# A change to a kernel

A Trainium2 kernel in raw Bass. Each change is traced through the code before it is run; then its result is given, and at the end why.

## The inputs

From the reference program:

~~~python
kernel_name = 'mk_flamingo_gated_d2_seqx_r8_46d15c'
~~~

The reference program's inputs, by name, type and shape:

~~~text
x: float32 [2, 256, 128]
ctx_1024: float32 [2, 512, 128]
mask_1x1xSxS2_bk0: bool [1, 1, 256, 512]
mask_BxSxS2_bk1: bool [2, 256, 512]
g_xattn: float32 [2]
g_ffn: float32 [2]
L0_xattn_Wq: float32 [128, 128]
L0_xattn_bq: float32 [128]
L0_xattn_Wk: float32 [128, 128]
L0_xattn_bk: float32 [128]
L0_xattn_Wv: float32 [128, 128]
L0_xattn_bv: float32 [128]
L0_xattn_Wo: float32 [128, 128]
L0_xattn_bo: float32 [128]
L0_ffn_weight: float32 [128, 128]
L1_xattn_W_Q: float32 [1024, 128]
L1_xattn_b_Q: float32 [1024]
L1_xattn_W_K: float32 [1024, 128]
L1_xattn_b_K: float32 [1024]
L1_xattn_W_V: float32 [1024, 128]
L1_xattn_b_V: float32 [1024]
L1_xattn_W_out: float32 [128, 1024]
L1_xattn_b_out: float32 [128]
L1_ffn_Wg: float32 [128, 32]
L1_ffn_W1: float32 [32, 128, 64]
L1_ffn_W2: float32 [32, 64, 128]
L1_ffn_W3: float32 [32, 128, 64]
L1_ffn_Ws1: float32 [128, 128]
L1_ffn_Ws2: float32 [128, 128]
L1_ffn_Ws3: float32 [128, 128]
~~~

## The kernel

This version passes the check below. Parts that the changes do not touch are left out, as marked.

~~~python
import concourse.bass as bass
from concourse import mybir
from contextlib import ExitStack
F32 = mybir.dt.float32
F32R = mybir.dt.float32r
BF16 = mybir.dt.bfloat16
U8 = mybir.dt.uint8
ALU = mybir.AluOpType
ACT = mybir.ActivationFunctionType
X = mybir.AxisListType.X
P = 128
B, SQ, SK = 2, 256, 512
TOK = B * SQ
NT = TOK // P
NC = B * SK // P
NQ = SQ // P
NK = SK // P
LN_EPS = 1e-5
COL, NCOLS = {}, 0
for _name, _n in (("bq0", 4), ("bk0", 4), ("bq1", 8), ("bk1", 8), ("gates", 4), ("lo_k", 1), ("lo_q", 1),
                  ("head_row", 4), ("neg_half", 4), ("bv0", 4), ("bv1", 8)):
    COL[_name], NCOLS = slice(NCOLS, NCOLS + _n), NCOLS + _n
FAR = 1.7e38
EXPERTS, HID, TOP = 32, 64, 4
CAP = 4 * TOK * TOP // EXPERTS
PAIRS = EXPERTS // 2
HALVES = PAIRS + 1
LEAD = 6
NS, NP, NCOL = 3, 6, 8
NV = 4
class Block:
    def __init__(self, m, layer, b, g, first):
        self.m, self.layer, self.b, self.g, self.first = m, layer, b, g, first
        self.heads, self.width, self.depth = ((4, 32, 8), (2, 64, 64))[layer]
        self.groups = (4, 8)[layer]
        self.units = self.heads * NQ
        self.end = first + self.units
        last = layer == 1 and b == B - 1 and g == self.groups - 1
        self.mix_at = self.end + (1 if last else (2, 3)[layer])
        self.copy_at = self.mix_at + (2 if layer == 1 and not last else 1)
        self.out_at = self.copy_at + 1
def make_blocks():
    blocks, first = [], 0
    for layer in range(2):
        for b in range(B):
            for g in range((4, 8)[layer]):
                blocks.append(Block(len(blocks), layer, b, g, first))
                first = blocks[-1].end
    return blocks
BLOCKS = make_blocks()
TOTAL = BLOCKS[-1].end
EXPERTS_AT = TOTAL + 2
LN01_AT = 6
Y_DONE = {(k.layer, k.b): k.out_at + 1 for k in BLOCKS if k.g == k.groups - 1}
def make_plan():
    before = [("k", 0), ("ln", 0, 0), ("q", 0), ("v", 0)]
    plan = {}
    ahead = ({"k": 13, "q": 11, "v": 10}, {"k": 11, "q": 9, "v": 4})
    for k in BLOCKS[1:]:
        for name, slots in ahead[k.layer].items():
            plan.setdefault(k.first - slots, []).append((name, k.m))
    plan.setdefault(4, []).append(("turn_fw",))
    plan.setdefault(LN01_AT + 5, []).append(("ln", 0, 1))
    for b in range(B):
        for o, job in ((4, ("ln", 1, b)), (7, ("rotate", b)), (11, ("turn_xq", b)), (13, ("ffn", b)),
                       (17, ("ln", 2, b))):
            plan.setdefault(Y_DONE[0, b] + o, []).append(job)
    after = {}
    for o, name in ((4, "ln"), (6, "logits"), (11, "rank"), (13, "turn_gate")):
        for b in range(B):
            job = (name, 3, b) if name == "ln" else (name, b)
            (after if b else plan).setdefault(Y_DONE[1, b] + o, []).append(job)
    order = before + [j for t in sorted(plan) for j in plan[t]] + [j for o in sorted(after) for j in after[o]]
    number = {j: n for n, j in enumerate(order)}
    last = [j for o in after for j in after[o]]
    place, count = {}, [0, 0]
    for j in order:
        i = 1 if j in last else number[j] % 2
        place[j] = (i, count[i])
        count[i] += 1
    highs, count = {}, 0
    for j in order:
        if j[0] in ("k", "q"):
            count += 1
            highs[j] = count
    return before, plan, after, number, place, highs
BEFORE, PLAN, AFTER, NUMBER, PLACE, HIGHS = make_plan()
MORE_ON_ACT = (36, 46, 48, 68, 70, 78, 80, 102, 110, 112)
SPREAD_STEP = 8
SPREAD_AT = [BLOCKS[12].first + 1 + 4 * i for i in range(EXPERTS // SPREAD_STEP)]
def on_act(u):
    return u % 2 == 1 or u in MORE_ON_ACT
def unit(u):
    k = [k for k in BLOCKS if k.first <= u < k.end][0]
    return (k, *divmod(u - k.first, NQ))
def build(nc, a, out):
    ctx = ExitStack()
    with ctx:
        def sb(name, shape, dt=F32):
            return ctx.enter_context(nc.sbuf_tensor(name, shape, dt))
        def sem(name):
            return ctx.enter_context(nc.semaphore(name))
        bank = [ctx.enter_context(nc.psum_tensor(f"bank{i}", [P, 512], F32)) for i in range(8)]
        score_bank = bank[0:2]
        turn_bank = bank[2:4]
        mix_bank, y_bank = bank[4], bank[7]
        job_banks = bank[5:7]
        u_bank, v_bank, g_bank, moe_bank = bank[0:2], bank[2:4], bank[5], (bank[4], bank[7])
        ident = sb("ident", [P, P])
        had = sb("had", [P, P])
        cols = sb("cols", [P, NCOLS])
        lo_k, lo_q = cols[:, COL["lo_k"]], cols[:, COL["lo_q"]]
        head_row, gates = cols[:, COL["head_row"]], cols[:, COL["gates"]]
        bq0, bk0, bv0, bq1, bk1, bv1 = (cols[:, COL[n]] for n in ("bq0", "bk0", "bv0", "bq1", "bk1", "bv1"))
        neg_half = cols[:, COL["neg_half"]]
        tanh_g = sb("tanh_g", [P, 4])
# ... lines 117 to 125 left out
        tmp = sb("tmp", [P, NQ, P])
        masked = sb("masked", [P, NS, SK])
        probs = sb("probs", [P, NP, SK])
        neg_max = sb("neg_max", [P, NCOL])
        sums = sb("sums", [P, NCOL])
        rsum = sb("rsum", [P, NCOL])
        probsT = sb("probsT", [P, 2, 4, NK, SQ])
        mixT = sb("mixT", [P, 2, SQ])
        val = sb("val", [P, NV, NK, P])
        high_k = sb("high_k", [P, SK], F32R)
        high_q = sb("high_q", [P, SQ], F32R)
        stack_f = sb("stack_f", [P, SQ])
        w0T = sb("w0T", [P, 4, 4, P])
        minus_bq0 = sb("minus_bq0", [P, 4])
        minus_bk0 = sb("minus_bk0", [P, 4])
        bo0 = sb("bo0", [P, P])
        m0_u8 = sb("m0_u8", [P, NQ, SK], U8)
        mask0 = sb("mask0", [P, NQ, SK], BF16)
        k0 = sb("k0", [P, 2, SK], F32R)
        q0 = sb("q0", [P, 2, 4, SQ], F32R)
        w1T = sb("w1T", [P, 8, 4, P])
        bo1 = sb("bo1", [P, P])
        m1_u8 = sb("m1_u8", [P, B, NQ, SK], U8)
        mask1 = sb("mask1", [P, B, NQ, SK], BF16)
        k1_high = sb("k1_high", [P, 2, SK], F32R)
        k1_low = sb("k1_low", [P, 2, SK], F32R)
        q1_split = sb("q1_split", [P, 2, 2, SQ], F32R)
        k1_both = sb("k1_both", [P, 2, 2, SK], F32R)
        q1 = sb("q1", [P, 2, 2, 2, SQ], F32R)
        q1_high, q1_both = q1[:, :, :, 0, :], q1[:, :, :, 1, :]
        fw = sb("fw", [P, P])
        fq = sb("fq", [P, P])
        fs = sb("fs", [P, 2, P])
        fcol = sb("fcol", [P, 4])
        fwT = sb("fwT", [P, P])
        xh = sb("xh", [P, NQ, P])
        xq = sb("xq", [P, NQ, P])
        xqT = sb("xqT", [P, SQ])
        qs = sb("qs", [P, 3, NQ])
        wg = sb("wg", [P, EXPERTS])
        we1 = sb("we1", [P, HALVES, P])
        we3 = sb("we3", [P, HALVES, P])
        we2 = sb("we2", [P, HALVES, P])
        lg = sb("lg", [P, NQ])
        ls = sb("ls", [P, NQ])
        lr = sb("lr", [P, NQ])
        ex = sb("ex", [P, NQ, EXPERTS])
        sc = sb("sc", [P, NQ, EXPERTS])
        top8 = sb("top8", [P, NQ, 8])
        above = sb("above", [P, NQ, EXPERTS])
        equal = sb("equal", [P, NQ, EXPERTS])
        run = sb("run", [P, NQ, EXPERTS])
# ... lines 178 to 194 left out
        warm_ready = sem("warm_ready")
        mask_ready = [sem("mask0_ready"), sem("mask1_ready")]
        tanh_ready = sem("tanh_ready")
        fw_ready = sem("fw_ready")
        dve_step = sem("dve_step")
        var_ready = sem("var_ready")
        rstd_ready = sem("rstd_ready")
        minus_ready = sem("minus_ready")
        xn_ready = sem("xn_ready")
        scored = sem("scored")
        maxed = sem("maxed")
        exped = sem("exped")
        recipped = sem("recipped")
        normed = sem("normed")
        turned = sem("turned")
        copied = [sem("copied0"), sem("copied1")]
        mixed = sem("mixed")
        mix_copied = sem("mix_copied")
        projected_out = sem("projected_out")
        job_done = sem("job_done")
        job_free = [sem("job_free0"), sem("job_free1")]
        half_done = sem("half_done")
        high_ready = sem("high_ready")
        k_stacked = [sem("k_stacked0"), sem("k_stacked1")]
        q_stacked = [sem("q_stacked0"), sem("q_stacked1")]
        q0_ready = sem("q0_ready")
        y_used = sem("y_used")
        xq_ready = sem("xq_ready")
        lmax_ready = sem("lmax_ready")
        sel_ready = sem("sel_ready")
        spread_ready = sem("spread_ready")
        wgt_ready = sem("wgt_ready")
        gate_copied = sem("gate_copied")
        gateT_ready = sem("gateT_ready")
        u_ready = sem("u_ready")
        v_ready = sem("v_ready")
        g_ready = sem("g_ready")
        silu_ready = sem("silu_ready")
        prod_ready = sem("prod_ready")
        hid_ready = sem("hid_ready")
        down_done = sem("down_done")
        stored = sem("stored")
        LN = {(0, 0): 0, (0, 1): 1, (1, 0): 2, (2, 0): 3, (1, 1): 4, (2, 1): 5, (3, 0): 6, (3, 1): 7}
        def ln_tiles(n, b):
            return range(NQ * b, NQ * b + NQ)
        def xn_count(n, b):
            return NQ * (LN[n, b] + 1)
        def freed(job):
            return job_free[PLACE[job][0]], PLACE[job][1] + 1
        block = ctx.enter_context(nc.Block())
        @block.sync
        def _(sp):
            sp.dma_start(x_sb[:, 0:NQ, :], a["x"][:, 0:NQ, :]).then_inc(ld["x0"], 16)
            sp.dma_start(ctxT[:, 0:SK], a["ctxT"][:, 0:SK]).then_inc(ld["ctx0"], 16)
            sp.dma_start(m0_u8[:, :, :], a["mask0"]).then_inc(ld["m0"], 16)
            sp.dma_start(bo0[:, :], a["L0_xattn_bo"].partition_broadcast(P)).then_inc(ld["bo0"], 16)
            sp.dma_start(w0T[:, 1:4, :, :], a["w0T"][:, 1:4, :, :]).then_inc(ld["w0"], 16)
            sp.dma_start(fw[:, :], a["L0_ffn_weight"]).then_inc(ld["fw"], 16)
            sp.dma_start(x_sb[:, NQ:NT, :], a["x"][:, NQ:NT, :]).then_inc(ld["x1"], 16)
            sp.dma_start(ctxT[:, SK:2 * SK], a["ctxT"][:, SK:2 * SK]).then_inc(ld["ctx1"], 16)
            sp.dma_start(had[:, :], a["hadamard"]).then_inc(ld["had"], 16)
            sp.dma_start(m1_u8[:, :, :, :], a["mask1"]).then_inc(ld["m1"], 16)
            sp.dma_start(w1T[:, :, :, :], a["w1T"]).then_inc(ld["w1"], 16)
            sp.dma_start(bo1[:, :], a["L1_xattn_b_out"].partition_broadcast(P)).then_inc(ld["bo1"], 16)
            sp.dma_start(wg[:, :], a["L1_ffn_Wg"]).then_inc(ld["moe"], 16)
            for w, name in ((we1, "we1"), (we3, "we3"), (we2, "we2")):
                sp.dma_start(w[:, :, :], a[name]).then_inc(ld["moe"], 16)
            own = [slice(64 * h, 64 * h + 64) for h in range(2)]
            def stack_k(k):
                i = k.m % 2
                sp.wait_ge(*freed(("k", k.m)))
                sp.wait_ge(scored, BLOCKS[k.m - 2].end)
                for h in range(2):
                    sp.dma_start(k1_both[own[h], i, h, :].bitcast(F32), k1_low[own[h], i, :].bitcast(F32)).then_inc(k_stacked[i], 16)
                    sp.dma_start(k1_both[own[1 - h], i, h, :].bitcast(F32), k1_high[own[h], i, :].bitcast(F32)).then_inc(k_stacked[i], 16)
            def stack_q(k):
                i = k.m % 2
                sp.wait_ge(*freed(("q", k.m)))
                sp.wait_ge(scored, BLOCKS[k.m - 2].end)
                for h in range(2):
                    for copy in range(2):
                        sp.dma_start(q1[own[h], i, h, copy, :].bitcast(F32),
                                     q1_split[own[h], i, 0, :].bitcast(F32)).then_inc(q_stacked[i], 16)
                    sp.dma_start(q1_both[own[1 - h], i, h, :].bitcast(F32),
                                 q1_split[own[h], i, 1, :].bitcast(F32)).then_inc(q_stacked[i], 16)
            for t in sorted(PLAN):
                for j in PLAN[t]:
                    if j[0] in ("k", "q") and BLOCKS[j[1]].layer == 1:
                        (stack_k if j[0] == "k" else stack_q)(BLOCKS[j[1]])
            for b in range(B):
                sp.wait_ge(y_used, 5 + b)
                sp.dma_start(out.rearrange("b (t p) d -> p b t d", p=P)[:, b, :, :],
                             x_sb[:, NQ * b:NQ * b + NQ, :]).then_inc(stored, 16)
            sp.wait_ge(stored, 16 * B)
        @block.gpsimd
        def _(pool):
            late = [0]
            def publish_late(ins):
                late[0] += 1
                ins.then_inc(late_ready, 1)
                pool.wait_ge(late_ready, late[0])
            def rstd_of(n, b):
                pool.wait_ge(var_ready, LN[n, b] + 1)
                ts = ln_tiles(n, b)
                cols = slice(ts[0], ts[-1] + 1)
                pool.tensor_tensor(rstd[:, cols], veps[:, cols], neg_half[:, cols], ALU.pow).then_inc(rstd_ready, 1)
            def norm(u):
                pool.wait_ge(recipped, u + 1)
                p = probs[:, u % NP, :]
                pool.tensor_scalar(p, p, rsum[:, u % NCOL:u % NCOL + 1], 1.0, ALU.mult, ALU.mult).then_inc(normed, 1)
            def q_stack(m):
                pool.wait_ge(*freed(("q", m)))
                if m >= 2:
                    pool.wait_ge(scored, BLOCKS[m - 2].end)
                for j in range(4):
                    pool.tensor_scalar(q0[:, m % 2, j, :], stack_f[:, :], head_row[:, j:j + 1], 1.0,
                                       ALU.mult, ALU.mult).then_inc(q0_ready, 1)
            pool.memset(warm[:, :], 0.0).then_inc(warm_ready, 1)
            publish_late(pool.memset(val[:, :, :, :], 0.0))
            publish_late(pool.memset(q1_high[64:P, :, 0, :].bitcast(F32), 0.0))
            publish_late(pool.memset(q1_high[0:64, :, 1, :].bitcast(F32), 0.0))
            pool.wait_ge(ld["cols"], 16)
            rstd_of(0, 0)
# ... lines 318 to 320 left out
            for t in range(-LEAD, TOTAL):
                if 0 <= t + LEAD - 3 < TOTAL:
                    norm(t + LEAD - 3)
                for job in PLAN.get(t - 1, ()):
                    if job[0] == "q" and BLOCKS[job[1]].layer == 0:
                        q_stack(job[1])
                if t == LN01_AT + 1:
# ... lines 328 to 333 left out
                if t == Y_DONE[1, 0] + 2:
                    rstd_of(3, 0)
                if t >= 12 and t % 2 == 0 and t < 12 + 2 * B * NQ:
                    pool.wait_ge(ld["m1"], 16)
                    b, i = divmod((t - 12) // 2, NQ)
# ... lines 339 to 349 left out
        def _(act):
# ... lines 351 to 353 left out
            def exp(u):
                act.wait_ge(maxed, u + 1)
                if u >= NP:
                    act.wait_ge(turned, u - NP + 1)
                if u >= NCOL:
                    act.wait_ge(recipped, u - NCOL + 1)
                c = u % NCOL
                act.activation(probs[:, u % NP, :], masked[:, u % NS, :], ACT.Exp, scale=-1.0,
                               bias=neg_max[:, c:c + 1], accum_out=sums[:, c:c + 1]).then_inc(exped, 1)
            def copy_turned(u):
                k, h, qt = unit(u)
                act.wait_ge(turned, u + 1)
                if k.m >= 2:
                    act.wait_ge(mixed, k.m - 1)
                act.activation(probsT[:, k.m % 2, h, :, qt * P:qt * P + P],
                               turn_bank[u % 2][:, :].rearrange("p (k q) -> p k q", q=P),
                               ACT.Copy).then_inc(copied[u % 2], 1)
            def mix_copy(k):
                act.wait_ge(mixed, k.m + 1)
                if k.m >= 2:
                    act.wait_ge(projected_out, k.m - 1)
                act.activation(mixT[:, k.m % 2, :], mix_bank[:, 0:SQ], ACT.Identity,
                               bias=(bv0, bv1)[k.layer][:, k.g:k.g + 1]).then_inc(mix_copied, 1)
            def job(j):
                name, n = j[0], NUMBER[j]
                if name in ("v", "ffn", "rank"):
                    return
                job_bank, free = job_banks[PLACE[j][0]], job_free[PLACE[j][0]]
                act.wait_ge(job_done, n + 1)
                if name in ("k", "q"):
                    k = BLOCKS[j[1]]
                    cols = SK if name == "k" else SQ
                    i, row = k.m % 2, slice(k.g, k.g + 1)
                    if k.layer == 0:
                        high, sign, bias = ((high_q, lo_q, minus_bq0), (high_k, lo_k, minus_bk0))[name == "k"]
                        if k.m == 0:
                            act.wait_ge(minus_ready, 2)
                        else:
                            act.wait_ge(*freed((name, k.m - 1)))
                        act.activation(high[:, :], job_bank[:, 0:cols], ACT.Identity, bias=bias[:, row],
                                       scale=sign[:, 0:1]).then_inc(high_ready, 1)
                        return
                    bias = (bq1, bk1)[name == "k"]
                    act.wait_ge(scored, BLOCKS[k.m - 2].end)
                    high = k1_high[:, i, :] if name == "k" else q1_split[:, i, 0, :]
                    act.activation(high, job_bank[:, 0:cols], ACT.Identity, bias=bias[:, row]).then_inc(high_ready, 1)
                elif name == "ln":
                    ts = ln_tiles(*j[1:])
                    act.activation(xnT[:, j[1] % 3, ts[0] * P:(ts[-1] + 1) * P], job_bank[:, 0:len(ts) * P],
                                   ACT.Copy).then_inc(free, 1)
                elif name == "rotate":
                    act.activation(xh[:, :, :].rearrange("p t c -> p (t c)"), job_bank[:, 0:SQ], ACT.Copy).then_inc(free, 1)
                elif name == "turn_fw":
                    act.activation(fwT[:, :], job_bank[:, 0:P], ACT.Copy).then_inc(free, 1)
                elif name == "turn_xq":
                    act.activation(xqT[:, :], job_bank[:, 0:SQ], ACT.Copy).then_inc(free, 1)
                elif name == "logits":
                    act.wait_ge(lmax_ready, j[1] + 1)
                    for t in range(NQ):
                        ins = act.activation(ex[:, t, :], job_bank[:, t * EXPERTS:(t + 1) * EXPERTS], ACT.Exp,
                                             bias=lg[:, t:t + 1], accum_out=ls[:, t:t + 1])
                        ins.then_inc(*((free, 1) if t == NQ - 1 else (half_done, 1)))
                elif name == "turn_gate":
                    act.activation(gate_full[:, :], job_bank[0:2 * EXPERTS, 0:SQ], ACT.Copy).then_inc(gate_copied, 1)
                    act.activation(gate_hi[:, :], job_bank[0:2 * EXPERTS, 0:SQ], ACT.Copy).then_inc(free, 1)
            act.wait_ge(warm_ready, 1)
            act.activation(warm[:, :], warm[:, :], ACT.Exp)
            act.wait_ge(ld["cols"], 16)
# ... lines 422 to 424 left out
            def attend(t):
                for k in BLOCKS:
                    if t == k.copy_at:
                        mix_copy(k)
                for j in PLAN.get(t - 1, ()):
                    job(j)
                if 0 <= t + LEAD - 2 < TOTAL:
                    exp(t + LEAD - 2)
                if 0 <= t - 1 < TOTAL and on_act(t - 1):
                    copy_turned(t - 1)
            for t in range(-LEAD, EXPERTS_AT):
# ... lines 436 to 456 left out
        def _(dve):
            steps = [0]
            def step(ins):
                steps[0] += 1
                ins.then_inc(dve_step, 1)
                dve.wait_ge(dve_step, steps[0])
            def steps_of(instructions):
                for ins in instructions:
                    steps[0] += 1
                    ins.then_inc(dve_step, 1)
                dve.wait_ge(dve_step, steps[0])
            def ln_stats(n, b):
                ts = ln_tiles(n, b)
                steps_of([dve.bn_stats(stats[:, t, :], x_sb[:, t, :]) for t in ts])
                steps_of([dve.bn_aggr(mv[:, t, :], stats[:, t, :]) for t in ts])
                cols = slice(ts[0], ts[-1] + 1)
                dve.tensor_scalar(veps[:, cols], mv[:, cols, 1], LN_EPS, None, ALU.add).then_inc(var_ready, 1)
            def ln_norm(n, b):
                dve.wait_ge(rstd_ready, LN[n, b] + 1)
                for t in ln_tiles(n, b):
                    dve.tensor_scalar(xn[:, t, :], x_sb[:, t, :], mv[:, t, 0:1], rstd[:, t:t + 1],
                                      ALU.subtract, ALU.mult).then_inc(xn_ready, 1)
            def add_y(layer, b, bias, gate):
                x = x_sb[:, NQ * b:NQ * b + NQ, :]
                y = (moe_bank[b][:, 0:SQ] if layer == 2 else y_bank[:, b * SQ:b * SQ + SQ]).rearrange("p (t c) -> p t c", c=P)
                if bias is not None:
                    step(dve.tensor_tensor(tmp[:, :, :], y, bias[:, :].unsqueeze(1).to_broadcast([P, NQ, P]), ALU.add))
                    y = tmp[:, :, :]
                dve.scalar_tensor_tensor(out=x, in0=y, scalar=tanh_g[:, gate:gate + 1], in1=x,
                                         op0=ALU.mult, op1=ALU.add).then_inc(y_used, 1)
                dve.wait_ge(y_used, 2 * layer + b + 1)
            def mask_max(u):
                k, h, qt = unit(u)
                dve.wait_ge(scored, u + 1)
                if u >= NS:
                    dve.wait_ge(exped, u - NS + 1)
                mask = mask0[:, qt, :] if k.layer == 0 else mask1[:, k.b, qt, :]
                c = u % NCOL
                dve.tensor_tensor_reduce(out=masked[:, u % NS, :], in0=score_bank[u % 2][:, :], in1=mask,
                                         scale=-float(k.depth) ** -0.5, scalar=3.0e38, op0=ALU.add, op1=ALU.min,
                                         accum_out=neg_max[:, c:c + 1]).then_inc(maxed, 1)
            def recip(u):
                c = u % NCOL
                dve.wait_ge(exped, u + 1)
                if u >= NCOL:
                    dve.wait_ge(normed, u - NCOL + 1)
                dve.reciprocal(rsum[:, c:c + 1], sums[:, c:c + 1]).then_inc(recipped, 1)
            def copy_turned(u):
                k, h, qt = unit(u)
                dve.wait_ge(turned, u + 1)
                if k.m >= 2:
                    dve.wait_ge(mixed, k.m - 1)
                dve.tensor_copy(probsT[:, k.m % 2, h, :, qt * P:qt * P + P],
                                turn_bank[u % 2][:, :].rearrange("p (k q) -> p k q", q=P)).then_inc(copied[u % 2], 1)
            def job(j):
                name, n = j[0], NUMBER[j]
                job_bank, free = job_banks[PLACE[j][0]], job_free[PLACE[j][0]]
                if name == "v":
                    k = BLOCKS[j[1]]
                    dve.wait_ge(job_done, n + 1)
                    if k.m >= NV:
                        dve.wait_ge(mixed, k.m - NV + 1)
                    if k.layer == 0:
                        dst = val[:, k.m % NV, :, :].rearrange("p k (j c) -> p k j c", c=32)[:, :, :, 0:8]
                        src = job_bank[:, :].rearrange("p (k j c) -> p k j c", j=4, c=32)[:, :, :, 0:8]
                    else:
                        dst = val[:, k.m % NV, :, :]
                        src = job_bank[:, :].rearrange("p (k c) -> p k c", c=P)
                    dve.tensor_copy(dst, src).then_inc(free, 1)
                elif name in ("k", "q"):
                    k = BLOCKS[j[1]]
                    i, row = k.m % 2, slice(k.g, k.g + 1)
                    if k.layer == 0:
                        if name == "k":
                            if k.m >= 2:
                                dve.wait_ge(scored, BLOCKS[k.m - 2].end)
                            dst, high, bias = k0[:, i, :], high_k, bk0
                        else:
                            if k.m >= 1:
                                dve.wait_ge(q0_ready, 4 * k.m)
                            dst, high, bias = stack_f[:, :], high_q, bq0
                        cols = SK if name == "k" else SQ
                        dve.wait_ge(high_ready, HIGHS[j])
                        dve.scalar_tensor_tensor(out=dst, in0=job_bank[:, 0:cols], scalar=bias[:, row],
                                                 in1=high[:, :].bitcast(F32), op0=ALU.add, op1=ALU.add).then_inc(free, 1)
                        return
                    dve.wait_ge(scored, BLOCKS[k.m - 2].end)
                    dve.wait_ge(high_ready, HIGHS[j])
                    if name == "k":
                        low, bank_in, bias, high = k1_low[:, i, :], job_bank[:, :], bk1, k1_high[:, i, :]
                    else:
                        low, bank_in, bias, high = q1_split[:, i, 1, :], job_bank[:, 0:SQ], bq1, q1_split[:, i, 0, :]
                    dve.scalar_tensor_tensor(out=low, in0=bank_in, scalar=bias[:, row], in1=high.bitcast(F32),
                                             op0=ALU.add, op1=ALU.subtract).then_inc(free, 1)
            def quantise(b, part):
                inv = qs[:, 2, :].unsqueeze(2).to_broadcast([P, NQ, P])
                scl = qs[:, 1, :].unsqueeze(2).to_broadcast([P, NQ, P])
                rounder = 1.5 * 2.0 ** 23
                if part == 0:
                    dve.wait_ge(*freed(("rotate", b)))
                    step(dve.tensor_reduce(qs[:, 0, :], xh[:, :, :], X, ALU.max, apply_absolute_value=True))
                    step(dve.tensor_scalar(qs[:, 1, :], qs[:, 0, :], 1e-5, 1.0 / 7.0, ALU.max, ALU.mult))
                    step(dve.reciprocal(qs[:, 2, :], qs[:, 1, :]))
                    step(dve.tensor_tensor(tmp[:, :, :], xh[:, :, :], inv, ALU.mult))
                    step(dve.tensor_scalar(tmp[:, :, :], tmp[:, :, :], rounder, -rounder, ALU.add, ALU.add))
                else:
                    step(dve.tensor_scalar(tmp[:, :, :], tmp[:, :, :], -8.0, 7.0, ALU.max, ALU.min))
                    step(dve.tensor_tensor(tmp[:, :, :], tmp[:, :, :], scl, ALU.mult))
                    step(dve.tensor_tensor(tmp[:, :, :], tmp[:, :, :], xh[:, :, :], ALU.subtract))
                    dve.tensor_tensor(xq[:, :, :], xh[:, :, :], tmp[:, :, :], ALU.add).then_inc(xq_ready, 1)
            def ternary(part):
                if part == 0:
                    dve.wait_ge(ld["fw"], 16)
                    step(dve.tensor_reduce(fcol[:, 0:1], fw[:, :], X, ALU.add, apply_absolute_value=True))
                    step(dve.tensor_scalar(fcol[:, 1:2], fcol[:, 0:1], 1.0 / P, 1e-5, ALU.mult, ALU.max))
                    step(dve.reciprocal(fcol[:, 2:3], fcol[:, 1:2]))
# ... lines 573 to 606 left out
            def router(b, o):
# ... lines 608 to 615 left out
                if o == 7 - b:
                    dve.wait_ge(job_done, NUMBER["logits", b] + 1)
                    job_bank = job_banks[PLACE["logits", b][0]]
                    logits = job_bank[:, 0:NQ * EXPERTS].rearrange("p (t e) -> p t e", e=EXPERTS)
                    dve.tensor_reduce(lg[:, :], logits, X, ALU.max, negate=True).then_inc(lmax_ready, 1)
                if o == 8:
                    dve.wait_ge(late_ready, 7)
# ... lines 623 to 655 left out
            dve.wait_ge(ld["cols"], 16)
            for dst, bias, sign in ((minus_bk0, bk0, lo_k), (minus_bq0, bq0, lo_q)):
                dve.tensor_scalar(dst[:, :], bias[:, :], sign[:, 0:1], None, ALU.mult).then_inc(minus_ready, 1)
            dve.wait_ge(ld["x0"], 16)
            ln_stats(0, 0)
# ... lines 661 to 665 left out
            for t in range(-LEAD, EXPERTS_AT):
# ... lines 667 to 672 left out
                for j in PLAN.get(t - 1, ()):
                    job(j)
                if 0 <= t - 1 < TOTAL and not on_act(t - 1):
                    copy_turned(t - 1)
                if t in (-4, -3, -2):
# ... lines 678 to 686 left out
            for b in range(B):
                for p in range(HALVES):
# ... lines 689 to 694 left out
                    if p < PAIRS:
# ... lines 696 to 698 left out
                        dve.tensor_tensor(hidT[:, i, :], g_bank[:, 0:SQ], prod[:, i, :], ALU.mult).then_inc(hid_ready, 1)
                    else:
                        dve.tensor_tensor(hidT[:, i, :], v_bank[i][:, 0:SQ], silu[:, i, :], ALU.mult).then_inc(hid_ready, 1)
                    if b == 0:
# ... lines 703 to 706 left out
        def _(pe):
            def turn_tiles(dst, tiles, rows=P):
                for t, src in enumerate(tiles):
                    ins = pe.transpose(dst[0:rows, t * P:t * P + P], src, ident[:, :])
                return ins
            def job(j):
                name, (i, before) = j[0], PLACE[j]
# ... lines 714 to 716 left out
                if name in ("k", "q", "v"):
                    k = BLOCKS[j[1]]
                    wT = (w0T, w1T)[k.layer][:, k.g, :, :]
                    if k.b == 0:
                        pe.wait_ge(ld["w1" if k.layer else "w0" if k.g else "w00"], 16)
                    if name != "q":
                        pe.wait_ge(ld[f"ctx{k.b}"], 16)
                    if name == "q":
                        pe.wait_ge(*freed(("ln", 2 * k.layer, k.b)))
                        ins = pe.matmul(job_bank[:, 0:SQ], wT[:, 0, :], xnT[:, 2 * k.layer, k.b * SQ:k.b * SQ + SQ],
                                        start=True, stop=True)
                    elif name == "k":
                        ins = pe.matmul(job_bank[:, :], wT[:, 1, :], ctxT[:, k.b * SK:k.b * SK + SK], start=True, stop=True)
                    else:
                        for i in range(NK):
                            c = (k.b * NK + i) * P
                            ins = pe.matmul(job_bank[:, i * P:i * P + P], ctxT[:, c:c + P], wT[:, 2, :], start=True, stop=True)
                elif name == "ln":
                    pe.wait_ge(xn_ready, xn_count(*j[1:]))
                    ins = turn_tiles(job_bank, [xn[:, t, :] for t in ln_tiles(*j[1:])])
                elif name == "rotate":
# ... lines 738 to 740 left out
                    for t in range(NQ):
                        c = b * SQ + t * P
                        ins = pe.matmul(job_bank[:, t * P:t * P + P], xnT[:, 1, c:c + P], had[:, :], start=True, stop=True)
                elif name == "turn_xq":
                    pe.wait_ge(xq_ready, j[1] + 1)
# ... lines 746 to 749 left out
                elif name == "ffn":
                    pe.wait_ge(*freed(("turn_fw",)))
                    pe.wait_ge(*freed(("turn_xq", j[1])))
                    for t in range(NQ):
                        ins = pe.matmul(job_bank[:, t * P:t * P + P], xqT[:, t * P:t * P + P], fwT[:, :], start=True, stop=True)
                elif name == "logits":
                    pe.wait_ge(ld["moe"], 16 * 4)
                    pe.wait_ge(*freed(("ln", 3, j[1])))
                    for t in range(NQ):
                        c = j[1] * SQ + t * P
                        ins = pe.matmul(job_bank[:, t * EXPERTS:(t + 1) * EXPERTS], xnT[:, 0, c:c + P], wg[:, :],
                                        start=True, stop=True)
                elif name == "rank":
                    pe.wait_ge(sel_ready, j[1] + 1)
                    for i in range(NQ):
                        t = j[1] * NQ + i
                        for s in range(t + 1):
                            ins = pe.matmul(job_bank[:, i * EXPERTS:(i + 1) * EXPERTS],
                                            (before_b if s == t else ones_b)[:, :], sel_b[:, s, :],
                                            start=(s == 0), stop=(s == t))
                else:
                    pe.wait_ge(wgt_ready, 2 * j[1] + 2)
                    ins = turn_tiles(job_bank, [wgt[:, t, :, :].rearrange("p a e -> p (a e)") for t in range(NQ)],
                                     rows=2 * EXPERTS)
                ins.then_inc(job_done, 1)
            def scores(u):
                k, h, qt = unit(u)
                dst = score_bank[u % 2][:, :]
                i, q = k.m % 2, slice(qt * P, qt * P + P)
                pe.wait_ge(*freed(("k", k.m)))
                if u >= 2:
                    pe.wait_ge(maxed, u - 1)
                if k.layer == 0:
                    pe.wait_ge(q0_ready, 4 * k.m + h + 1)
                    pe.matmul(dst, q0[:, i, h, q], k0[:, i, :], start=True, stop=True).then_inc(scored, 1)
                else:
                    pe.wait_ge(late_ready, 3)
                    pe.wait_ge(k_stacked[i], 64 * ((k.m - 8) // 2 + 1))
                    pe.wait_ge(q_stacked[i], 96 * ((k.m - 8) // 2 + 1))
                    pe.matmul(dst, q1_high[:, i, h, q], k1_high[:, i, :], start=True, stop=False)
                    pe.matmul(dst, q1_both[:, i, h, q], k1_both[:, i, h, :], start=False, stop=True).then_inc(scored, 1)
            def turn(u):
                pe.wait_ge(normed, u + 1)
                if u >= 2:
                    pe.wait_ge(copied[u % 2], u // 2)
                turn_tiles(turn_bank[u % 2], [probs[:, u % NP, i * P:i * P + P] for i in range(NK)]).then_inc(turned, 1)
            def mix(k):
                for i in range(2):
                    pe.wait_ge(copied[i], k.end // 2)
                pe.wait_ge(*freed(("v", k.m)))
                if k.m >= 1:
                    pe.wait_ge(mix_copied, k.m)
                w = k.width
                for i in range(NK):
                    for h in range(k.heads):
                        ins = pe.matmul(mix_bank[w * h:w * h + w, 0:SQ], val[:, k.m % NV, i, w * h:w * h + w],
                                        probsT[:, k.m % 2, h, i, :], start=(i == 0), stop=(i == NK - 1))
                ins.then_inc(mixed, 1)
            def project_out(k):
                pe.wait_ge(mix_copied, k.m + 1)
                if k.g == 0 and (k.layer or k.b):
                    pe.wait_ge(y_used, 2 * k.layer + k.b)
                for t in range(NQ):
                    c = k.b * SQ + t * P
                    ins = pe.matmul(y_bank[:, c:c + P], mixT[:, k.m % 2, t * P:t * P + P],
                                    (w0T, w1T)[k.layer][:, k.g, 3, :], start=(k.g == 0 and t == 0),
                                    stop=(k.g == k.groups - 1), skip_group_check=True)
                ins.then_inc(projected_out, 1)
            for j in BEFORE:
# ... lines 819 to 821 left out
            def attend(t):
                if 0 <= t + LEAD < TOTAL:
                    scores(t + LEAD)
                for j in PLAN.get(t, ()):
                    job(j)
                for k in BLOCKS:
                    if t == k.mix_at:
                        mix(k)
                    if t == k.out_at:
                        project_out(k)
                if 0 <= t < TOTAL:
                    turn(t)
            for t in range(-LEAD, EXPERTS_AT):
                attend(t)
            def down(n):
                b, p = divmod(n, HALVES)
                pe.wait_ge(hid_ready, n + 1)
                for t in range(NQ):
                    ins = pe.matmul(moe_bank[b][:, t * P:t * P + P], hidT[:, n % 2, t * P:t * P + P], we2[:, p, :],
                                    start=(p == 0 and t == 0), stop=(p == PAIRS), skip_group_check=True)
                ins.then_inc(down_done, 1)
            pe.wait_ge(maxed, TOTAL)
# ... lines 844 to 846 left out
            for b in range(B):
                xT = xnT[:, 0, b * SQ:b * SQ + SQ]
                for p in range(HALVES):
# ... lines 850 to 855 left out
                    if n >= 2:
                        pe.wait_ge(silu_ready, n - 1)
                    pe.matmul(u_bank[i][:, 0:SQ], we1[:, p, :], xT, start=True, stop=True).then_inc(u_ready, 1)
                    if n >= 2:
                        pe.wait_ge(hid_ready, n - 1)
                    pe.matmul(v_bank[i][:, 0:SQ], we3[:, p, :], xT, start=True, stop=True).then_inc(v_ready, 1)
                    if p < PAIRS:
                        if p == 0:
# ... lines 864 to 866 left out
                        pe.matmul(g_bank[:, 0:SQ], spread[:, 2 * p:2 * p + 2, :].rearrange("p e h -> p (e h)"),
                                  gateT[:, b * SQ:b * SQ + SQ], start=True, stop=True).then_inc(g_ready, 1)
                    if n >= 1:
                        down(n - 1)
# ... lines 871 to 874 left out
def lay_out(inputs, np):
    f = {n: np.asarray(v) for n, v in inputs.items()}
    new = {}
    new["x"] = f["x"].reshape(NT, P, P).transpose(1, 0, 2)
    new["ctxT"] = f["ctx_1024"].reshape(B * SK, P).T
    new["mask0"] = f["mask_1x1xSxS2_bk0"].reshape(NQ, P, SK).transpose(1, 0, 2)
    new["mask1"] = f["mask_BxSxS2_bk1"].reshape(B, NQ, P, SK).transpose(2, 0, 1, 3)
    w0T = np.zeros((P, 4, 4, P), np.float32)
    for i, n in enumerate(("L0_xattn_Wq", "L0_xattn_Wk")):
        w = f[n].reshape(4, 32, P).transpose(2, 0, 1)
        w0T[:, :, i, :] = np.tile(w, (1, 1, 4))
# ... lines 886 to 899 left out
    for n, w in (("bq0", "L0_xattn_bq"), ("bk0", "L0_xattn_bk")):
        cols[:, COL[n]] = np.tile(f[w].reshape(4, 32).T, (4, 1))
    for n, w in (("bq1", "L1_xattn_b_Q"), ("bk1", "L1_xattn_b_K")):
        cols[:, COL[n]] = f[w].reshape(8, P).T
    cols.reshape(4, 32, NCOLS)[:, 0:8, COL["bv0"]] = f["L0_xattn_bv"].reshape(4, 4, 8).transpose(1, 2, 0)
# ... lines 905 to 917 left out
    for n in ("L0_xattn_bo", "L0_ffn_weight", "L1_xattn_b_out", "L1_ffn_Wg"):
        new[n] = f[n]
    return new
def kernel(**inputs):
    import numpy as _np
    import concourse.bacc as _bacc
    from concourse import mybir as _mybir
    from concourse.bass_utils import run_bass_kernel_spmd as _run
    nc = _bacc.Bacc("TRN2", target_bir_lowering=False, num_devices=1)
    arrays, args = {}, {}
    def give(name, array):
        arrays[f"in_{name}"] = array
        args[name] = nc.dram_tensor(f"in_{name}", array.shape, _mybir.dt.from_np(array.dtype), kind="ExternalInput").ap()
    for name, array in lay_out(inputs, _np).items():
        give(name, _np.ascontiguousarray(array))
    out = nc.dram_tensor("out_0", (2, 256, 128), _mybir.dt.float32, kind="ExternalOutput").ap()
    build(nc, args, out)
    r = _run(nc, [arrays], core_ids=[0])
    return r.results[0]["out_0"]
~~~

## The check

Each version is built for the chip and then run in the instruction-level simulator with its race detector on. The run must end, and the outputs must be finite and agree with the reference within bounds. A version can fail by a data race, a semaphore race, a deadlock, NaN or inf, wrong values, a read of memory that it has not written, or a refusal by the build. The simulator fills memory that was never written with NaN and refuses most reads of bytes that still belong to an earlier tile.

## Change 1, to the kernel above

~~~diff
--- before.py
+++ after.py
@@ -28,6 +28,7 @@
 LEAD = 6
 NS, NP, NCOL = 3, 6, 8
 NV = 4
+NKQ = 3
 class Block:
     def __init__(self, m, layer, b, g, first):
         self.m, self.layer, self.b, self.g, self.first = m, layer, b, g, first
@@ -55,7 +56,7 @@
 def make_plan():
     before = [("k", 0), ("ln", 0, 0), ("q", 0), ("v", 0)]
     plan = {}
-    ahead = ({"k": 13, "q": 11, "v": 10}, {"k": 11, "q": 9, "v": 4})
+    ahead = ({"k": 13, "q": 11, "v": 10}, {"k": 13, "q": 11, "v": 4})
     for k in BLOCKS[1:]:
         for name, slots in ahead[k.layer].items():
             plan.setdefault(k.first - slots, []).append((name, k.m))
@@ -90,6 +91,8 @@
 SPREAD_AT = [BLOCKS[12].first + 1 + 4 * i for i in range(EXPERTS // SPREAD_STEP)]
 def on_act(u):
     return u % 2 == 1 or u in MORE_ON_ACT
+def turns_of_stack(m):
+    return (m - 8) // NKQ + 1
 def unit(u):
     k = [k for k in BLOCKS if k.first <= u < k.end][0]
     return (k, *divmod(u - k.first, NQ))
@@ -147,11 +150,11 @@
         bo1 = sb("bo1", [P, P])
         m1_u8 = sb("m1_u8", [P, B, NQ, SK], U8)
         mask1 = sb("mask1", [P, B, NQ, SK], BF16)
-        k1_high = sb("k1_high", [P, 2, SK], F32R)
+        k1_high = sb("k1_high", [P, NKQ, SK], F32R)
         k1_low = sb("k1_low", [P, 2, SK], F32R)
         q1_split = sb("q1_split", [P, 2, 2, SQ], F32R)
-        k1_both = sb("k1_both", [P, 2, 2, SK], F32R)
-        q1 = sb("q1", [P, 2, 2, 2, SQ], F32R)
+        k1_both = sb("k1_both", [P, NKQ, 2, SK], F32R)
+        q1 = sb("q1", [P, NKQ, 2, 2, SQ], F32R)
         q1_high, q1_both = q1[:, :, :, 0, :], q1[:, :, :, 1, :]
         fw = sb("fw", [P, P])
         fq = sb("fq", [P, P])
@@ -215,8 +218,8 @@
         job_free = [sem("job_free0"), sem("job_free1")]
         half_done = sem("half_done")
         high_ready = sem("high_ready")
-        k_stacked = [sem("k_stacked0"), sem("k_stacked1")]
-        q_stacked = [sem("q_stacked0"), sem("q_stacked1")]
+        k_stacked = [sem(f"k_stacked{i}") for i in range(NKQ)]
+        q_stacked = [sem(f"q_stacked{i}") for i in range(NKQ)]
         q0_ready = sem("q0_ready")
         y_used = sem("y_used")
         xq_ready = sem("xq_ready")
@@ -261,22 +264,22 @@
                 sp.dma_start(w[:, :, :], a[name]).then_inc(ld["moe"], 16)
             own = [slice(64 * h, 64 * h + 64) for h in range(2)]
             def stack_k(k):
-                i = k.m % 2
+                i, s = k.m % 2, k.m % NKQ
                 sp.wait_ge(*freed(("k", k.m)))
-                sp.wait_ge(scored, BLOCKS[k.m - 2].end)
+                sp.wait_ge(scored, BLOCKS[k.m - NKQ].end)
                 for h in range(2):
-                    sp.dma_start(k1_both[own[h], i, h, :].bitcast(F32), k1_low[own[h], i, :].bitcast(F32)).then_inc(k_stacked[i], 16)
-                    sp.dma_start(k1_both[own[1 - h], i, h, :].bitcast(F32), k1_high[own[h], i, :].bitcast(F32)).then_inc(k_stacked[i], 16)
+                    sp.dma_start(k1_both[own[h], s, h, :].bitcast(F32), k1_low[own[h], i, :].bitcast(F32)).then_inc(k_stacked[s], 16)
+                    sp.dma_start(k1_both[own[1 - h], s, h, :].bitcast(F32), k1_high[own[h], s, :].bitcast(F32)).then_inc(k_stacked[s], 16)
             def stack_q(k):
-                i = k.m % 2
+                i, s = k.m % 2, k.m % NKQ
                 sp.wait_ge(*freed(("q", k.m)))
-                sp.wait_ge(scored, BLOCKS[k.m - 2].end)
+                sp.wait_ge(scored, BLOCKS[k.m - NKQ].end)
                 for h in range(2):
                     for copy in range(2):
-                        sp.dma_start(q1[own[h], i, h, copy, :].bitcast(F32),
-                                     q1_split[own[h], i, 0, :].bitcast(F32)).then_inc(q_stacked[i], 16)
-                    sp.dma_start(q1_both[own[1 - h], i, h, :].bitcast(F32),
-                                 q1_split[own[h], i, 1, :].bitcast(F32)).then_inc(q_stacked[i], 16)
+                        sp.dma_start(q1[own[h], s, h, copy, :].bitcast(F32),
+                                     q1_split[own[h], i, 0, :].bitcast(F32)).then_inc(q_stacked[s], 16)
+                    sp.dma_start(q1_both[own[1 - h], s, h, :].bitcast(F32),
+                                 q1_split[own[h], i, 1, :].bitcast(F32)).then_inc(q_stacked[s], 16)
             for t in sorted(PLAN):
                 for j in PLAN[t]:
                     if j[0] in ("k", "q") and BLOCKS[j[1]].layer == 1:
@@ -394,8 +397,13 @@
                                        scale=sign[:, 0:1]).then_inc(high_ready, 1)
                         return
                     bias = (bq1, bk1)[name == "k"]
-                    act.wait_ge(scored, BLOCKS[k.m - 2].end)
-                    high = k1_high[:, i, :] if name == "k" else q1_split[:, i, 0, :]
+                    if name == "k":
+                        act.wait_ge(scored, BLOCKS[k.m - NKQ].end)
+                        high = k1_high[:, k.m % NKQ, :]
+                    else:
+                        if k.m >= 10:
+                            act.wait_ge(q_stacked[(k.m - 2) % NKQ], 96 * turns_of_stack(k.m - 2))
+                        high = q1_split[:, i, 0, :]
                     act.activation(high, job_bank[:, 0:cols], ACT.Identity, bias=bias[:, row]).then_inc(high_ready, 1)
                 elif name == "ln":
                     ts = ln_tiles(*j[1:])
@@ -540,11 +548,14 @@
                         dve.scalar_tensor_tensor(out=dst, in0=job_bank[:, 0:cols], scalar=bias[:, row],
                                                  in1=high[:, :].bitcast(F32), op0=ALU.add, op1=ALU.add).then_inc(free, 1)
                         return
-                    dve.wait_ge(scored, BLOCKS[k.m - 2].end)
                     dve.wait_ge(high_ready, HIGHS[j])
                     if name == "k":
-                        low, bank_in, bias, high = k1_low[:, i, :], job_bank[:, :], bk1, k1_high[:, i, :]
+                        if k.m >= 10:
+                            dve.wait_ge(k_stacked[(k.m - 2) % NKQ], 64 * turns_of_stack(k.m - 2))
+                        low, bank_in, bias, high = k1_low[:, i, :], job_bank[:, :], bk1, k1_high[:, k.m % NKQ, :]
                     else:
+                        if k.m >= 10:
+                            dve.wait_ge(q_stacked[(k.m - 2) % NKQ], 96 * turns_of_stack(k.m - 2))
                         low, bank_in, bias, high = q1_split[:, i, 1, :], job_bank[:, 0:SQ], bq1, q1_split[:, i, 0, :]
                     dve.scalar_tensor_tensor(out=low, in0=bank_in, scalar=bias[:, row], in1=high.bitcast(F32),
                                              op0=ALU.add, op1=ALU.subtract).then_inc(free, 1)
@@ -784,10 +795,11 @@
                     pe.matmul(dst, q0[:, i, h, q], k0[:, i, :], start=True, stop=True).then_inc(scored, 1)
                 else:
                     pe.wait_ge(late_ready, 3)
-                    pe.wait_ge(k_stacked[i], 64 * ((k.m - 8) // 2 + 1))
-                    pe.wait_ge(q_stacked[i], 96 * ((k.m - 8) // 2 + 1))
-                    pe.matmul(dst, q1_high[:, i, h, q], k1_high[:, i, :], start=True, stop=False)
-                    pe.matmul(dst, q1_both[:, i, h, q], k1_both[:, i, h, :], start=False, stop=True).then_inc(scored, 1)
+                    s = k.m % NKQ
+                    pe.wait_ge(k_stacked[s], 64 * turns_of_stack(k.m))
+                    pe.wait_ge(q_stacked[s], 96 * turns_of_stack(k.m))
+                    pe.matmul(dst, q1_high[:, s, h, q], k1_high[:, s, :], start=True, stop=False)
+                    pe.matmul(dst, q1_both[:, s, h, q], k1_both[:, s, h, :], start=False, stop=True).then_inc(scored, 1)
             def turn(u):
                 pe.wait_ge(normed, u + 1)
                 if u >= 2:
~~~

### Trace

1. The diff, hunk by hunk.
 - `NKQ = 3` is new.
 - In `ahead`, layer 1 moves k from 11 to 13 slots and q from 9 to 11.
 - `turns_of_stack(m)` is new.
 - `k1_high`, `k1_both` and `q1` go from two slots to `NKQ`. `k1_low` and `q1_split` keep two.
 - `k_stacked` and `q_stacked` become three semaphores each.
 - `stack_k` and `stack_q` write slot `s = k.m % NKQ` and wait for `BLOCKS[k.m - NKQ].end`.
 - ACT's layer 1 k job waits for the block three back. Its q job waits on `q_stacked` of m-2.
 - DVE loses `wait_ge(scored, BLOCKS[k.m - 2].end)` in layer 1 and gains waits on the stack semaphores.
 - `scores` reads slot s.

2. Numbers. Layer 0 has 8 blocks of 8 units (0 to 63) and layer 1 has 16 blocks of 4 units, so `TOTAL` is 128. Block 8 starts at 64, block 9 at 68, block 23 at 124. Slots are 8→2, 9→0, 10→1, 11→2, 23→2. `turns_of_stack` gives 1, 1, 1, 2 and, for 23, 15//3+1 = 6. Slot 2 serves 8, 11, 14, 17, 20, 23, which is six turns. The counts agree.

3. Can ACT overwrite a `k1_high` slot still in use? For m = 11 it waits for `scored >= BLOCKS[8].end` = 68. PE reached that after `freed(("k", 8))`, which covers DVE's read, and after `k_stacked[2] >= 64`, which covers both DMA reads. For m = 8 to 10 the slots are fresh. `scored` closes it.

4. Does the removed DVE wait leave `k1_low` open? Its only readers are the stack DMAs. At m = 10, slot 0 was last read for m = 8, and DVE waits for `k_stacked[2] >= 64`. Four DMAs of 16 make 64, so every one of them has landed. At m = 23 it waits for block 21: slot 0, turns 13//3+1 = 5, 320. Slot 0 serves 9, 12, 15, 18, 21, so the fifth turn is right. No hazard there.

5. `q1_split` has readers in DVE (`in1=high`) and in six DMAs. ACT's q job at m = 10 waits for `q_stacked[2] >= 96`. Those DMAs were issued after `freed(("q", 8))`, hence after DVE's read. DVE waits on the same count before writing half 1. Blocks 8 and 9 are first uses.

6. Can another turn's DMA increments meet a stack wait early? The Trainium skill's DMA page warns that two in-flight DMAs on one semaphore can fill each other's counts. Within one turn only the full 64 or 96 is awaited. The DMAs of m+3 are issued after `scored >= BLOCKS[m].end`, and PE scored block m only after that full count. Turns therefore do not mix.

7. Do the destination slots have complete contents? For h = 0 the DMA fills q1 partitions 0:64, copies 0 and 1, and `q1_both` on 64:128. `q1_high[64:P, :, 0, :]` is zeroed for all three slots by the memset, whose slice is `:`. h = 1 mirrors this. PE waits for `late_ready >= 3`, which is the third publish. `k1_both` gets both halves. Nothing is unwritten, and the memsets touch bytes disjoint from the DMAs.

8. Is there a cycle? With F the first unit of m, PE runs job k at t = F-13, after `scores(F-7)`. ACT waits for the end of block m-3, which is at most F-8, already issued by PE. The stack of m-2 waits for the release of its own job and for block m-5. SP's order is k8, q8, k9, q9. q of m is at F-11 and k of m+1 at F-9. Scores of m begin at t = F-6, after both. The q8 job, at t = 53, needs `ln` (1→2, 0); `Y_DONE[0, 0]` follows block 3: end 32, mix 34, copy 35, out 36, so 37. `ln 2` for b = 0 is at 54.

9. That last item needs care. Job ("q", 8) needs `freed(("ln", 2, 0))`, and `plan` puts ("ln", 2, 0) at 37 + 17 = 54, while q8 is at 64 - 11 = 53. `order` follows sorted t, and PE runs PLAN[53] before PLAN[54]. At t = 53 PE therefore waits in the q branch for `pe.wait_ge(*freed(("ln", 2 * k.layer, k.b)))`, with 2 * 1 = 2 and b = 0. The ln 2 job itself is a transpose on PE, issued at t = 54.

10. Check `Y_DONE` again. Block 3 has first 24 and end 32. `mix_at = end + (2, 3)[0]` = 34, `copy_at` = 35 and `out_at` = 36, so `Y_DONE[0, 0]` = 37. The offset for ("ln", 2, b) is 17, giving 54. In the passing code q8 was at 64 - 9 = 55, one slot after 54, so the old value respected the dependency. The new 53 precedes it.

11. Can the semaphore be met otherwise? `freed(job)` returns `job_free[PLACE[job][0]], PLACE[job][1] + 1`, a count in the order of jobs on that bank. ln (2, 0) is placed after q8 in `order`. If both are on the same bank, its count exceeds q8's own. If on the other, job_free there must reach ln's position, which only a release of ln itself gives. That release comes from ACT after `job_done >= n + 1`, which PE has not issued. PE is in order, so it waits on something that it would itself produce later. Nothing closes this.

12. For b = 1, block 16 starts at 96, so q16 is at 85. `Y_DONE[0, 1]` is 64+5 = 69, and ln (2, 1) is at 86. The same inversion occurs there, where the old 87 was after it.

13. Space: the change adds 2048 + 4096 + 4096 = 10240 bytes per partition. The printed tensors come to 187224 bytes after the change. Adding x_sb, ctxT, xn and xnT, sized from their uses, gives about 201.6 thousand, against the about 208 KiB that the Trainium skill's SBUF page leaves usable. The remaining expert buffers are declared on left-out lines, so a total cannot be settled. A build refusal stays possible.

14. Weighing: the slot rotation and its semaphores hold. The plan inversion at t = 53 is certain on every schedule: PE blocks on q8 before the transposes of ln (2, 0). It needs no unseen line except the head of PE's `job`, which cannot reorder jobs. The forecast is a deadlock, with a space refusal as the lesser alternative.

Verdict before the run: it deadlocks (chance of passing: 3 in 100).

### Result

The version deadlocked.

~~~text
DeadlockException: Deadlock detected!
simulate(): machine quiescent with 23 timeline(s) still parked — deadlock:
  core 0 I-1030: parked on SemWait { wait: SyncWait { sync_type: semaphore, id: 138, ant_name: Some("job_done"), wait_mode: sem_ge_imm, wait_value: Some(33), wait_reg: None }, receive_overhead_ns: 8 }
  core 0 I-2294: parked on SemWait { wait: SyncWait { sync_type: semaphore, id: 142, ant_name: Some("high_ready"), wait_mode: sem_ge_imm, wait_value: Some(18), wait_reg: None }, receive_overhead_ns: 7 }
  core 0 I-4159: parked on SemWait { wait: SyncWait { sync_type: semaphore, id: 140, ant_name: Some("job_free1"), wait_mode: sem_ge_imm, wait_value: Some(17), wait_reg: None }, receive_overhead_ns: 29 }
  core 0 I-488: parked on SemWait { wait: SyncWait { sync_type: semaphore, id: 130, ant_name: Some("recipped"), wait_mode: sem_ge_imm, wait_value: Some(59), wait_reg: None }, receive_overhead_ns: 35 }
[cut]
~~~

## Trying a fix

Steps 9 to 12 found it: `job_done` 33 is ("q", 8), `high_ready` 18 its high half, and `job_free1` 17 the release of ("ln", 2, 0), numbered next. Only blocks 8 and 16 invert, so only their q jobs need return to nine slots; the rest keep eleven.

~~~diff
--- before.py
+++ after.py
@@ -60,5 +60,6 @@
     for k in BLOCKS[1:]:
         for name, slots in ahead[k.layer].items():
-            plan.setdefault(k.first - slots, []).append((name, k.m))
+            wait_ln = 2 if (k.layer, k.g, name) == (1, 0, "q") else 0
+            plan.setdefault(k.first - slots + wait_ln, []).append((name, k.m))
     plan.setdefault(4, []).append(("turn_fw",))
     plan.setdefault(LN01_AT + 5, []).append(("ln", 0, 1))
~~~

Jobs ("q", 8) and ("q", 16) move to slots 55 and 87, after their ln jobs at 54 and 86. `NUMBER`, `PLACE` and `HIGHS` follow the new order, and SP still meets q of m before k of m+1. Space is unchanged and this version built. The remaining risk is a job bank whose release stands on a left-out line, or a race in the three-slot rotation that the deadlock hid; both look small. Chance of passing: 87 in 100.

The patched version passed the check.

The run confirms that the order of `("q", 8)` against its layer norm was the fault that stopped the failing run. The patch moves `("q", 16)` as well, so the run does not test that second inversion alone. The run showed no race in the three-slot rotation; the patched version was not run on a chip. The patch cures the fault. It gives up the two extra slots of lead for those two q jobs only. The wait in the q branch stays as it was, and layer 1's other q jobs and all its k jobs keep the change's lead.

## Why change 1 failed

The deciding rule comes from the code: one engine's program cannot wait on what it issues later. Before the change, nine slots of lead put `("q", 8)` at 55 and `("q", 16)` at 87, one slot after the layer norms they read. That distance was the only protection, since `make_plan` compares no job with the jobs it waits for. A chip would hang too; the Trainium skill's page on debugging hangs names unsatisfiable waits as a cause.

The trace in hindsight. The forecast of a deadlock was right. Steps 9 to 11 decided it and hold: 53 comes before 54, and nothing else can release the wait. Step 11 left the bank conditional; counting the plan puts `("ln", 2, 0)` on the bank of index 1. Step 12's second inversion, 85 against 86, is real but was never reached; the patch removes it as well. Step 13's doubt about space rested on left-out lines, and the result settles it: the failing version built and ran, and the patched version has the same tensors. The reasoning of steps 2 to 7 on the rotation is borne out in the simulator by the patched version, which keeps it.

To carry over. When a change moves jobs earlier in a static plan, compare each moved job's new slot with the slots of the jobs it waits for on the same in-order engine, especially for the first group of each layer and batch.
